# A change to a kernel

A Trainium2 kernel in Tile. Each change is traced through the code before it is run; then its result is given, and at the end why.

## The inputs

From the reference program:

~~~python
kernel_name = 'mk_adj_preln_d2_adj_256_422be1'
~~~

The reference program's inputs, by name, type and shape:

~~~text
x: float32 [64, 256, 256]
adj: float32 [64, 256, 256]
L0_gnn_W: float32 [256, 256]
L0_gnn_b: float32 [256]
L1_gnn_w_se: float32 [3, 256]
L1_gnn_b_se: float32 [3]
L1_gnn_conv1_w: float32 [256, 256, 1]
L1_gnn_bn1_g: float32 [256]
L1_gnn_bn1_b: float32 [256]
L1_gnn_bn1_m: float32 [256]
L1_gnn_bn1_v: float32 [256]
L1_gnn_conv2_w: float32 [256, 256, 17]
L1_gnn_bn2_g: float32 [256]
L1_gnn_bn2_b: float32 [256]
L1_gnn_bn2_m: float32 [256]
L1_gnn_bn2_v: float32 [256]
L1_gnn_w_msg: float32 [256, 256]
L1_gnn_b_msg: float32 [256]
L1_gnn_w_ih: float32 [768, 512]
L1_gnn_b_ih: float32 [768]
L1_gnn_w_hh: float32 [768, 256]
L1_gnn_b_hh: float32 [768]
~~~

## The kernel

This version passes the check below. Parts that the changes do not touch are left out, as marked.

~~~python
from contextlib import ExitStack
import numpy as np
import concourse.bass as bass
import concourse.tile as tile
from concourse import mybir
from concourse.masks import make_identity
from concourse._compat import with_exitstack
FP = mybir.dt.float32
AF = mybir.ActivationFunctionType
ALU = mybir.AluOpType
AX = mybir.AxisListType
PSUM = bass.MemoryType.PSUM
DRAM = bass.MemoryType.DRAM
EPS = 1e-5
TINY = 1.1754944e-38
W32 = 32
ODD = (1, 5, 9, 13, -15, -11, -7, -3)
TWO = (2, 10, -14, -6)
FOUR = (4, -12)
CPLX = (8,) + FOUR + TWO + ODD
SLOT = {f: 2 + 2 * k for k, f in enumerate(CPLX)}
def turn_of(f):
    return 2.0 * np.pi * f / W32
def dft_table(n, tiles):
    tab = np.zeros((128, 2, W32, 9), np.float64)
    p = np.arange(128)
    for b in range(2):
        for k in range(9):
# ... lines 29 to 33 left out
            for f in CPLX:
                a = turn_of(f) * (w % W32)
                tab[:, b, SLOT[f], k] = inside * np.cos(a) / 16.0
                tab[:, b, SLOT[f] + 1, k] = inside * -np.sin(a) / 16.0
    return tab.astype(np.float32)
class Z:
    def __init__(self, t, s, step=1):
        self.both = t[:, s : s + step + 1 : step, :]
        self.re = t[:, s, :]
        self.im = t[:, s + step, :]
def add(e, o, a, b):
    e.tensor_tensor(o, a, b, ALU.add)
def sub(e, o, a, b):
    e.tensor_tensor(o, a, b, ALU.subtract)
R2 = float(np.sqrt(0.5))
class Deferred:
    def __init__(self, tc, engine, tag, steps):
        self.tc, self.engine, self.tag, self.steps = tc, engine, tag, steps
    def __getattr__(self, op):
        def put(*args, **kwargs):
            def go():
                self.tc.keep_in_program_order(getattr(self.engine, op)(*args, **kwargs))
            wide = "2" if len(args[0].shape) > 2 else ""
            self.steps.append((self.tag + wide, go))
        return put
class Pinned:
    def __init__(self, tc, engine):
        self.tc, self.engine = tc, engine
    def __getattr__(self, op):
        def put(*args, **kwargs):
            return self.tc.keep_in_program_order(getattr(self.engine, op)(*args, **kwargs))
        return put
class Paced:
    def __init__(self, g, v):
        self.line, self.room = [], {"g": 0.0, "v": 0.0}
        self.g, self.v = self._end("g", g), self._end("v", v)
    def _end(self, key, engine):
        line = self.line
        class End:
            def __getattr__(self, op):
                def put(*args, **kwargs):
                    o = args[0].shape
                    wide = int(np.prod(o[1:])) // 256
                    cost = {"g": 0.3 + 0.5 * wide, "v": 0.15 + 0.27 * wide}[key]
                    line.append((key, cost, lambda: getattr(engine, op)(*args, **kwargs)))
                return put
        return End()
    def issue(self, v, g):
        for key, us in (("v", v), ("g", g)):
            self.room[key] = min(self.room[key] + us, 3.0)
        while self.line and self.room[self.line[0][0]] > 0.0:
            key, cost, go = self.line.pop(0)
            self.room[key] -= cost
            go()
    def drain(self):
        while self.line:
            self.line.pop(0)[2]()
class Stream:
    COST = {"G": 0.8, "G2": 1.4, "V": 0.5, "V2": 0.9, "A": 0.4, "S": 1.8}
    def __init__(self, steps, ready):
        self.steps, self.ready, self.at = steps, ready, 0
    def done(self):
        return self.at == len(self.steps)
    def issue(self, room):
        last = None
        while not self.done() and self.ready():
            tag, go = self.steps[self.at]
            engine = "G" if tag == "S" else tag[0]
            if room[engine] < self.COST[tag] or {last, engine} == {"V", "G"}:
                return
            room[engine] -= self.COST[tag]
            last = engine
            self.at += 1
            go()
def fft8(v, g, X, A):
    B = list(X)
    steps = []
    def first(m):
        def go():
            add(g, A[m].both, X[m].both, X[m + 4].both)
            sub(g, X[m].both, X[m].both, X[m + 4].both)
        return go
    def left():
        add(g, X[4].both, A[0].both, A[2].both)
        sub(g, A[0].both, A[0].both, A[2].both)
        add(g, X[5].both, A[1].both, A[3].both)
        sub(g, A[1].both, A[1].both, A[3].both)
        add(g, A[2].both, X[4].both, X[5].both)
        sub(g, A[3].both, X[4].both, X[5].both)
        sub(g, X[4].re, A[0].re, A[1].im)
        add(g, X[4].im, A[0].im, A[1].re)
        add(g, X[5].re, A[0].re, A[1].im)
        sub(g, X[5].im, A[0].im, A[1].re)
    def right():
        sub(g, X[6].re, B[1].re, B[1].im)
        add(g, X[6].im, B[1].re, B[1].im)
        add(g, X[7].re, B[3].re, B[3].im)
        sub(g, X[7].im, B[3].re, B[3].im)
        sub(g, A[0].re, B[0].re, B[2].im)
        add(g, A[0].im, B[0].im, B[2].re)
        add(g, A[1].re, B[0].re, B[2].im)
        sub(g, A[1].im, B[0].im, B[2].re)
        sub(g, X[1].re, X[6].re, X[7].re)
        add(g, X[1].im, X[6].im, X[7].im)
        add(g, X[3].re, X[6].re, X[7].re)
        sub(g, X[3].im, X[6].im, X[7].im)
        v.scalar_tensor_tensor(X[0].both, X[1].both, R2, A[0].both, ALU.mult, ALU.add)
        v.scalar_tensor_tensor(X[2].both, X[1].both, -R2, A[0].both, ALU.mult, ALU.add)
        v.scalar_tensor_tensor(X[6].re, X[3].im, -R2, A[1].re, ALU.mult, ALU.add)
        v.scalar_tensor_tensor(X[6].im, X[3].re, R2, A[1].im, ALU.mult, ALU.add)
        v.scalar_tensor_tensor(X[7].re, X[3].im, R2, A[1].re, ALU.mult, ALU.add)
        v.scalar_tensor_tensor(X[7].im, X[3].re, -R2, A[1].im, ALU.mult, ALU.add)
    steps = [first(m) for m in range(4)] + [left, right]
    return steps, (A[2], X[0], X[4], X[6], A[3], X[2], X[5], X[7])
def fft4(g, X, T):
    add(g, T[0].both, X[0].both, X[2].both)
    sub(g, X[0].both, X[0].both, X[2].both)
    add(g, T[1].both, X[1].both, X[3].both)
    sub(g, X[1].both, X[1].both, X[3].both)
    add(g, X[2].both, T[0].both, T[1].both)
    sub(g, X[3].both, T[0].both, T[1].both)
    sub(g, T[0].re, X[0].re, X[1].im)
    add(g, T[0].im, X[0].im, X[1].re)
    add(g, T[1].re, X[0].re, X[1].im)
    sub(g, T[1].im, X[0].im, X[1].re)
    return (X[2], T[0], X[3], T[1])
@with_exitstack
def gnn_kernel(
# ... lines 162 to 169 left out
):
    nc = tc.nc
    B, N, D = x.shape
    P = 128
    KW = conv2_w.shape[2]
    NB = N // P
    DC = D // P
    G = 2
    NR = G * NB
    NG = 8
    WT = N // 16
    GROUPS = B // NG
    assert N == 256 and D == 256 and KW == 17 and B % NG == 0
    dram = ctx.enter_context(tc.tile_pool(name="dram", bufs=1, space=DRAM))
    def scratch(name, shape):
        return dram.tile(shape, FP, tag=name, name=name)
# ... lines 186 to 189 left out
    h1_d = [scratch(f"h1d_{g}", [P, NB * D]) for g in range(B)]
    wf_d = [scratch(f"wfd_{u}", [P, DC, 3 if u else 2, D]) for u in range(16)]
    const = ctx.enter_context(tc.tile_pool(name="const", bufs=1))
    ident = const.tile([P, P], FP, tag="ident", name="ident")
    make_identity(nc, ident)
    wiT = const.tile([P, 2 * DC, 3 * D], FP, tag="wiT", name="wiT")
    whT = const.tile([P, DC, 3 * D], FP, tag="whT", name="whT")
    bn = const.tile([P, 16], FP, tag="bn", name="bn")
    sc = const.tile([P, 2 * DC], FP, tag="sc", name="sc")
    sh = const.tile([P, 2 * DC], FP, tag="sh", name="sh")
    brzB = const.tile([P, 2 * D], FP, tag="brzB", name="brzB")
    bnB = const.tile([P, 2 * D], FP, tag="bnB", name="bnB")
    dft = const.tile([P, 2, W32, 9], FP, tag="dft", name="dft")
    flip = [0]
    def evict(dst, src):
        flip[0] ^= 1
        if flip[0]:
            nc.vector.tensor_copy(dst, src)
        else:
            nc.scalar.copy(dst, src)
    with ExitStack() as one:
        ps = one.enter_context(tc.tile_pool(name="ps", bufs=8, space=PSUM))
        wts = one.enter_context(tc.tile_pool(name="wts", bufs=1))
        io = one.enter_context(tc.tile_pool(name="io", bufs=2))
        work = one.enter_context(tc.tile_pool(name="work", bufs=2))
        small = one.enter_context(tc.tile_pool(name="small", bufs=3))
        taps = one.enter_context(tc.tile_pool(name="taps", bufs=1))
        def bank(name):
            return ps.tile([P, 512], FP, tag="ps", name=name)
        eye = wts.tile([P, NB, N], FP, tag="eye", name="eye")
# ... lines 220 to 222 left out
        mhalf = wts.tile([P, 2 * NR], FP, tag="mhalf", name="mhalf")
        nc.gpsimd.memset(mhalf, -0.5)
        w0T = wts.tile([P, DC, D], FP, tag="w0T", name="w0T")
        w1T = wts.tile([P, DC, D], FP, tag="w1T", name="w1T")
        wmT = wts.tile([P, DC, D], FP, tag="wmT", name="wmT")
        wsT = wts.tile([P, DC, 96], FP, tag="wsT", name="wsT")
        bse = wts.tile([96, 1], FP, tag="bse", name="bse")
        bse2 = wts.tile([96, 1], FP, tag="bse2", name="bse2")
        b0B = wts.tile([P, D], FP, tag="b0B", name="b0B")
        b1B = wts.tile([P, NB, D], FP, tag="b1B", name="b1B")
        bmB = wts.tile([P, NB, D], FP, tag="bmB", name="bmB")
        w2T = [
            taps.tile([P, KW + 1, D], FP, tag=f"w2T{cc}", name=f"w2T_{cc}") for cc in range(DC)
        ]
        Ls = [wts.tile([96, N], FP, tag=f"L{k}", name=f"L_{k}") for k in range(2)]
        Rs = [wts.tile([96, N], FP, tag=f"R{k}", name=f"R_{k}") for k in range(2)]
# ... lines 239 to 242 left out
        prep = prep_stack.enter_context(tc.tile_pool(name="prep", bufs=1))
        def load_part(src, o0, i, tag):
            nat = prep.tile([P, 2, i], FP, tag=f"nat{i}", name=f"nat_{tag}_{o0}", bufs=2)
            nc.sync.dma_start(
                nat, src[o0 * P : (o0 + 2) * P].rearrange("(c p) i -> p c i", p=P)
            )
            return nat
        def turn_part(dst, nat, o0, i, tag, scale=None):
            if scale is not None:
                for k in range(2):
                    nc.scalar.mul(nat[:, k, :], nat[:, k, :], scale[:, o0 + k : o0 + k + 1])
            for i0 in range(0, i // P, 2):
                t = bank(f"t_{tag}_{i0}_{o0}")
                for q in range(2):
                    for k in range(2):
                        nc.tensor.transpose(
                            t[:, (q * 2 + k) * P : (q * 2 + k + 1) * P],
                            nat[:, k, (i0 + q) * P : (i0 + q + 1) * P],
                            ident,
                        )
                evict(
                    dst[:, i0 : i0 + 2, o0 * P : (o0 + 2) * P],
                    t.rearrange("p (q m) -> p q m", q=2),
                )
        def taps_load(hold, oc):
            w2n = prep.tile([P, D, KW], FP, tag="w2n", name=f"w2n_{oc}")
            nc.gpsimd.dma_start(w2n, conv2_w[oc * P : (oc + 1) * P])
            hold[oc] = w2n
        def taps_scale(hold, oc, part):
            w = hold[oc][:, part * 64 : (part + 1) * 64, :]
            nc.scalar.mul(w, w, sc[:, DC + oc : DC + oc + 1])
        def taps_part(hold, oc, cc, k0):
            n = min(4, KW - k0)
            t = bank(f"t_w2_{oc}_{cc}_{k0}")
            for k in range(n):
                nc.tensor.transpose(
                    t[:, k * P : (k + 1) * P],
                    hold[oc][:, cc * P : (cc + 1) * P, k0 + k],
                    ident,
                )
# ... lines 283 to 286 left out
        def gate_biases():
            bi = prep.tile([P, 2 * D], FP, tag="bi", name="bi")
            bh = prep.tile([P, 2 * D], FP, tag="bh", name="bh")
            nc.sync.dma_start(bi, b_ih[0 : 2 * D].partition_broadcast(P))
            nc.sync.dma_start(bh, b_hh[0 : 2 * D].partition_broadcast(P))
            nc.vector.tensor_tensor(brzB, bi, bh, ALU.add)
            nc.vector.tensor_tensor(brzB[:, D:], brzB[:, D:], brzB[:, 0:D], ALU.subtract)
            nc.sync.dma_start(bnB[:, 0:D], b_ih[2 * D : 3 * D].partition_broadcast(P))
            nc.sync.dma_start(bnB[:, D:], b_hh[2 * D : 3 * D].partition_broadcast(P))
            nc.sync.dma_start(dft, nc.inline_tensor(dft_table(N, WT), name="dft_c").ap())
        def norms_and_small():
            rows = prep.tile([16, P], FP, tag="rows", name="rows")
# ... lines 299 to 305 left out
            ve = prep.tile([P, 4], FP, tag="ve", name="ve")
            nc.vector.tensor_scalar(ve, bn[:, 12:16], EPS, None, ALU.add)
            rs = prep.tile([P, 4], FP, tag="rs", name="rs")
            nc.gpsimd.tensor_tensor(rs, ve, mhalf[:, :4], ALU.pow)
            nc.vector.tensor_tensor(sc, bn[:, 0:4], rs, ALU.mult)
            ms = prep.tile([P, 4], FP, tag="ms", name="ms")
            nc.vector.tensor_tensor(ms, bn[:, 8:12], sc, ALU.mult)
            nc.vector.tensor_tensor(sh, bn[:, 4:8], ms, ALU.subtract)
            ones = prep.tile([P, P], FP, tag="ones", name="ones")
            nc.vector.memset(ones, 1.0)
            dg = prep.tile([P, DC, P], FP, tag="dg", name="dg")
# ... lines 317 to 324 left out
            wsn = prep.tile([3, D], FP, tag="wsn", name="wsn")
# ... lines 326 to 345 left out
        hold = {}
# ... lines 347 to 354 left out
        nat = {}
        def gate_load(tag, src, o0, i):
            nat[tag, o0] = load_part(src, o0, i, tag)
        for tag, src, dst, i in (("wi", w_ih, wiT, 2 * D), ("wh", w_hh, whT, D)):
# ... lines 359 to 367 left out
        def filter_steps(cc, e, tmp, tmp2):
# ... lines 369 to 374 left out
            def store(steps, f, z):
                def go():
                    u = 1 + CPLX.index(f)
                    s = spec.tile([P, 3, D], FP, tag="st", name=f"st_{cc}_{u}", bufs=2)
                    pin = tc.keep_in_program_order
                    pin(nc.scalar.copy(s[:, 0, :], z.re))
                    pin(nc.gpsimd.tensor_tensor(s[:, 1, :], z.im, z.re, ALU.subtract))
                    pin(nc.gpsimd.tensor_tensor(s[:, 2, :], z.im, z.re, ALU.add))
                    nc.sync.dma_start(wf_d[u][:, cc], s)
                steps.append(("S", go))
# ... lines 385 to 390 left out
            def two_in():
                X = [Z(tmp, 0), Z(tmp, 2), Z(tmp, 4), Z(tmp, 6)]
# ... lines 393 to 406 left out
            def two_out():
                X = [Z(tmp, 0), Z(tmp, 2), Z(tmp, 4), Z(tmp, 6)]
                T = [Z(e, 8), Z(e, 10)]
                for f, z in zip(TWO, fft4(g, X, T)):
                    store(even, f, z)
# ... lines 412 to 426 left out
            def eight():
# ... lines 428 to 433 left out
                def go():
                    s = spec.tile([P, 2, D], FP, tag="st", name=f"st_{cc}_0", bufs=2)
                    pin = tc.keep_in_program_order
                    pin(nc.gpsimd.tensor_tensor(s[:, 0, :], e[:, 0, :], e[:, 1, :], ALU.add))
                    pin(nc.gpsimd.tensor_tensor(s[:, 1, :], e[:, 0, :], e[:, 1, :], ALU.subtract))
                    nc.sync.dma_start(wf_d[0][:, cc], s)
# ... lines 440 to 442 left out
            X = [Z(w, k, 8) for k in range(8)]
            A = [Z(tmp2, 2 * k) for k in range(4)]
            def rotated(z, angle, k):
                c, s = float(np.cos(angle)), float(np.sin(angle))
                a.mul(tmp2[:, k, :], z.im, s)
                a.mul(tmp2[:, k + 1, :], z.im, c)
                v.scalar_tensor_tensor(z.im, z.re, s, tmp2[:, k + 1, :], ALU.mult, ALU.add)
                v.scalar_tensor_tensor(z.re, z.re, c, tmp2[:, k, :], ALU.mult, ALU.subtract)
# ... lines 451 to 459 left out
        def load(g):
            xt = io.tile([P, NR, D], FP, tag="x", name=f"x_{g}", bufs=4)
            nc.sync.dma_start(xt, x[g : g + G].rearrange("b (c p) d -> p (b c) d", p=P))
            at = io.tile([P, NR, N], FP, tag="adj", name=f"adj_{g}", bufs=3)
            nc.sync.dma_start(at, adj[g : g + G].rearrange("b (c p) d -> p (b c) d", p=P))
            st[g].update(both=(xt, at))
            for b in range(G):
                rb = slice(b * NB, (b + 1) * NB)
                st[g + b].update(xt=xt[:, rb, :], at=at[:, rb, :])
        pin = tc.keep_in_program_order
        def row_moments(g):
            xt, _ = st[g]["both"]
            mv = small.tile([P, NR, 2], FP, tag="mv0", name=f"mv0_{g}", bufs=1)
            for r in range(NR):
                s6 = small.tile([P, 6], FP, tag="st", name=f"st0_{g}_{r}")
                pin(nc.vector.bn_stats(s6, xt[:, r, :]))
                pin(nc.vector.bn_aggr(mv[:, r, :], s6))
            st[g].update(mv=mv)
        def degrees(g):
            _, at = st[g]["both"]
            mv = st[g]["mv"]
            deg = small.tile([P, NR], FP, tag="deg", name=f"deg_{g}", bufs=1)
            pin(nc.vector.tensor_reduce(deg, at, AX.X, ALU.add))
            base = small.tile([P, 2 * NR], FP, tag="base", name=f"base_{g}", bufs=1)
            pin(nc.vector.tensor_scalar(base[:, :NR], deg, 1.0, TINY, ALU.add, ALU.max))
            pin(nc.vector.tensor_scalar(base[:, NR:], mv[:, :, 1], EPS, None, ALU.add))
            pn = small.tile([P, 2 * NR], FP, tag="pn", name=f"pn_{g}", bufs=1)
            pin(nc.vector.tensor_scalar(pn[:, :NR], deg, 1.0, 0.0, ALU.add, ALU.is_gt))
            pin(nc.vector.tensor_scalar(pn[:, NR:], mv[:, :, 0], -1.0, None, ALU.mult))
            st[g].update(base=base, pn=pn)
        def factors(g):
            base, pn = st[g]["base"], st[g]["pn"]
            pw = small.tile([P, 2 * NR], FP, tag="pw", name=f"pw_{g}")
            pin(nc.gpsimd.tensor_tensor(pw, base, mhalf, ALU.pow))
            dis = small.tile([P, NR], FP, tag="dis", name=f"dis_{g}")
            pin(nc.gpsimd.tensor_tensor(dis, pw[:, :NR], pn[:, :NR], ALU.mult))
            rsd = small.tile([P, NR], FP, tag="rsd", name=f"rsd_{g}")
            pin(nc.gpsimd.tensor_tensor(rsd, pw[:, NR:], dis, ALU.mult))
            nmr = small.tile([P, NR], FP, tag="nmr", name=f"nmr_{g}")
            pin(nc.gpsimd.tensor_tensor(nmr, pn[:, NR:], rsd, ALU.mult))
            st[g].update(rsd=rsd, nmr0=nmr, dis0=dis)
        def layer0_in(g):
            xt, _ = st[g]["both"]
            rsd, nmr, dis = st[g]["rsd"], st[g]["nmr0"], st[g]["dis0"]
            hs = work.tile([P, NR, D], FP, tag="hs", name=f"hs_{g}")
            for r in range(NR):
                pin(nc.scalar.activation(
                    hs[:, r, :], xt[:, r, :], AF.Relu,
                    bias=nmr[:, r : r + 1], scale=rsd[:, r : r + 1],
                ))
            for b in range(G):
                rb = slice(b * NB, (b + 1) * NB)
                st[g + b].update(hs=hs[:, rb, :], dis=dis[:, rb])
        def turn_adj(g):
            s = st[g]
            t = bank(f"at_{g}").rearrange("p (c i) -> p c i", c=NB)
            for jc in range(NB):
                for ic in range(NB):
                    nc.tensor.transpose(
                        t[:, jc, ic * P : (ic + 1) * P], s["at"][:, ic, jc * P : (jc + 1) * P], ident
                    )
            s["adjT"] = work.tile([P, NB, N], FP, tag="adjT", name=f"adjT_{g}", bufs=5)
            nc.scalar.copy(s["adjT"], t)
            s["adjH"] = work.tile([P, NB, N], FP, tag="adjH", name=f"adjH_{g}")
            nc.gpsimd.tensor_tensor(s["adjH"], s["adjT"], eye, ALU.add)
        def aggregate(g):
            s = st[g]
            t = bank(f"ag_{g}").rearrange("p (c i) -> p c i", c=DC)
            for fc in range(DC):
                for jc in range(NB):
                    nc.tensor.matmul(
                        t[:, fc, :], s["hs"][:, jc, fc * P : (fc + 1) * P], s["adjH"][:, jc, :],
                        start=(jc == 0), stop=(jc == NB - 1),
                    )
            s["aggT"] = work.tile([P, DC, N], FP, tag="aggT", name=f"aggT_{g}")
            nc.scalar.copy(s["aggT"], t)
        def project(g):
# ... lines 537 to 544 left out
            x2 = work.tile([P, NB, D], FP, tag="x2", name=f"x2_{g}")
            mv = small.tile([P, NB, 2], FP, tag="mv1", name=f"mv1_{g}")
            for ib in range(NB):
                pre = small.tile([P, D], FP, tag="pre", name=f"pre_{g}_{ib}", bufs=2)
# ... lines 549 to 554 left out
                s6 = small.tile([P, 6], FP, tag="st", name=f"st1_{g}_{ib}")
                nc.vector.bn_stats(s6, x2[:, ib, :])
                nc.vector.bn_aggr(mv[:, ib, :], s6)
            nc.sync.dma_start(x2_d[g].rearrange("(c p) d -> p c d", p=P), x2)
            rs = small.tile([P, NB], FP, tag="rs", name=f"rs_{g}")
            ve = small.tile([P, NB], FP, tag="ve", name=f"ve_{g}")
            nc.vector.tensor_scalar(ve, mv[:, :, 1], EPS, None, ALU.add)
            nm = small.tile([P, NB], FP, tag="nm", name=f"nm_{g}")
            nc.vector.tensor_scalar(nm, mv[:, :, 0], -1.0, None, ALU.mult)
            nc.gpsimd.tensor_tensor(rs, ve, mhalf[:, :NB], ALU.pow)
            nmr = small.tile([P, NB], FP, tag="nmr1", name=f"nmr1_{g}")
            nc.gpsimd.tensor_tensor(nmr, nm, rs, ALU.mult)
            s.update(x2=x2, nmr=nmr, rs=rs)
        def norm(g):
            s = st[g]
            x2, nmr, rs = s["x2"], s["nmr"], s["rs"]
            h2 = work.tile([P, NB, D], FP, tag="h2", name=f"h2_{g}", bufs=3)
            for ib in range(NB):
                nc.scalar.activation(
                    h2[:, ib, :], x2[:, ib, :], AF.Relu,
                    bias=nmr[:, ib : ib + 1], scale=rs[:, ib : ib + 1],
                )
            nc.sync.dma_start(
                h2_d[g // NG][(g % NG) * N : (g % NG + 1) * N].rearrange("(c p) d -> p c d", p=P),
                h2,
            )
            s["h2"] = h2
        def turn_h(g):
# ... lines 583 to 591 left out
            s["hT"] = work.tile([P, DC, N], FP, tag="h2T", name=f"h2T_{g}")
            nc.vector.tensor_copy(s["hT"], t)
            nc.sync.dma_start(hT_d[g].rearrange("p (c n) -> p c n", c=DC), s["hT"])
        def embed(g):
            s = st[g]
# ... lines 597 to 602 left out
            L, R = Ls[g % 2], Rs[g % 2]
            nc.vector.tensor_scalar(R[0:32, :], t[0:32, :N], bse[0:32, :], None, ALU.add)
            nc.vector.tensor_scalar(
                L[0:32, :], t[0:32, :N], 2.0, bse2[0:32, :], ALU.mult, ALU.add
# ... lines 607 to 609 left out
        def to_rows(g, wT, bias, tag, bufs):
# ... lines 611 to 618 left out
            o = work.tile([P, NB, D], FP, tag=tag, name=f"{tag}o_{g}", bufs=bufs)
            nc.vector.tensor_tensor(o, t, bias, ALU.add)
            nc.scalar.activation(o, o, AF.Relu)
            return o
        def conv1(g):
            h1 = to_rows(g, w1T, b1B, "c1", 2)
            nc.sync.dma_start(h1_d[g].rearrange("p (c d) -> p c d", c=NB), h1)
        def messages(g):
            st[g]["msg"] = to_rows(g, wmT, bmB, "ms", 2)
        def distance(g):
            s = st[g]
            L, R = Ls[g % 2], Rs[g % 2]
            t = bank(f"di_{g}").rearrange("p (c i) -> p c i", c=NB)
            for mc in range(NB):
                nc.tensor.matmul(
                    t[:, mc, :], L[:, mc * P : (mc + 1) * P], R, start=True, stop=True
                )
            e = work.tile([P, NB, N], FP, tag="e", name=f"e_{g}")
            nc.scalar.activation(e, t, AF.Exp)
            s["aT"] = work.tile([P, NB, N], FP, tag="aT", name=f"aT_{g}")
            nc.gpsimd.tensor_tensor(s["aT"], e, s["adjT"], ALU.mult)
        def pass_messages(g):
# ... lines 641 to 648 left out
            xn = work.tile([P, DC, N], FP, tag="xnT", name=f"xnT_{g}")
            nc.scalar.copy(xn, t)
            nc.sync.dma_start(xn_d[g].rearrange("p (c n) -> p c n", c=DC), xn)
            s.clear()
        load(0)
        turn_part(w0T, load_part(w0, 0, D, "w0"), 0, D, "w0")
        nc.sync.dma_start(b0B, b0.partition_broadcast(P))
        turn_adj(0)
        row_moments(0)
# ... lines 658 to 663 left out
        for n in range(B + 3):
# ... lines 665 to 674 left out
            if n % G == 0 and n + G < B:
                degrees(n + G)
                factors(n + G)
            room = {"G": 5.0, "V": 2.2, "A": 1.6}
            for stream in streams:
                stream.issue(room)
            if n >= 3:
                pass_messages(n - 3)
# ... lines 683 to 696 left out
            if n == 1:
                turn_part(w1T, nat1, 0, D, "w1", scale=sc[:, 0:DC])
            if 2 <= n <= B + 1:
                distance(n - 2)
                conv1(n - 2)
            if n >= 2 and later:
                for go in later[:3]:
                    go()
                later = later[3:]
                if not later:
                    prep_stack.close()
                    spec = one.enter_context(tc.tile_pool(name="spec", bufs=1))
                    e = spec.tile([P, 16, D], FP, tag="e", name="fe")
                    tmp = spec.tile([P, 8, D], FP, tag="tmp", name="ftmp")
                    tmp2 = spec.tile([P, 8, D], FP, tag="tmp2", name="ftmp2")
                    (e0, o0), (e1, o1) = (filter_steps(cc, e, tmp, tmp2) for cc in range(DC))
                    folds = 18
                    even0 = Stream(e0, lambda: True)
                    odd0 = Stream(o0, lambda: even0.at >= folds)
                    even1 = Stream(e1, even0.done)
                    odd1 = Stream(o1, lambda: even1.at >= folds and odd0.done())
                    streams = [even0, odd0, even1, odd1]
        assert streams and all(stream.done() for stream in streams)
    ps_m = ctx.enter_context(tc.tile_pool(name="ps_m", bufs=3, space=PSUM))
    ps_gate = ctx.enter_context(tc.tile_pool(name="ps_gate", bufs=2, space=PSUM))
    stream = ctx.enter_context(tc.tile_pool(name="stream", bufs=3))
    big = ctx.enter_context(tc.tile_pool(name="big", bufs=1))
    io2 = ctx.enter_context(tc.tile_pool(name="io2", bufs=2))
    sm2 = ctx.enter_context(tc.tile_pool(name="sm2", bufs=2))
    pe, act, vec, pool = (
        Pinned(tc, e) for e in (nc.tensor, nc.scalar, nc.vector, nc.gpsimd)
    )
    due = []
    paced = Paced(pool, vec)
    def after(beats, go):
        due.append([beats, go])
    def beat(us, v=0.0, g=0.0):
        now = []
        for d in list(due):
            d[0] -= 1
            if d[0] < 0:
                now.append(d[1])
                due.remove(d)
        for go in now:
            go()
        paced.issue(us - v, us - g)
    H1 = 4
    h1s = {}
    def h1_load(q, g):
        h1 = io2.tile([P, NB, D], FP, tag="h1l", name=f"h1l_{q}_{g}", bufs=H1)
        nc.sync.dma_start(h1, h1_d[q * NG + g].rearrange("p (c d) -> p c d", c=NB))
        h1s[q, g] = h1
    def spectra(q):
        Xf = big.tile([P, W32, DC, NG * WT], FP, tag="Xf", name=f"Xf_{q}")
        def keep(g, cb, t):
            act.copy(Xf[:, :, cb, g * WT : (g + 1) * WT], t)
        for g in range(NG):
            h1 = h1s.pop((q, g))
            for cb in range(DC):
                t = ps_m.tile([P, W32, WT], FP, tag="m", name=f"df_{q}_{g}_{cb}")
                for nb in range(NB):
                    pe.matmul(
                        t[:, :, 7 * nb : 7 * nb + 9],
                        h1[:, nb, cb * P : (cb + 1) * P],
                        dft[:, nb],
                        start=(nb == 0), stop=(nb == NB - 1), skip_group_check=True,
                    )
                beat(0.97)
                keep(g, cb, t)
            if g + H1 < NG:
                h1_load(q, g + H1)
        return Xf
    def sums(q, u, Xf):
        f = SLOT[CPLX[u - 1]]
        xs = stream.tile([P, DC, P], FP, tag="xs", name=f"xs_{q}_{u}", bufs=4)
        add(pool, xs, Xf[:, f], Xf[:, f + 1])
        return xs
    def product(q, u, Xf, xs, U):
        wf = stream.tile([P, DC, 3 if u else 2, D], FP, tag="wf", name=f"wf_{q}_{u}")
        nc.sync.dma_start(wf, wf_d[u])
        o = (
            Xf.rearrange("p s c w -> p s (c w)")[:, 2 * u : 2 * u + 2, :] if u < 8
            else U[:, 2 * u - 16 : 2 * u - 14, :]
        )
        def real(dst, src, k):
            for cb in range(DC):
                pe.matmul(
                    dst, src[:, cb, :], wf[:, cb, k, :], start=(cb == 0), stop=(cb == DC - 1)
                )
        t = ps_m.tile([P, 2, D], FP, tag="m", name=f"y_{q}_{u}")
        if u == 0:
            for s in range(2):
                real(t[:, s, :], Xf[:, s], s)
            after(1, lambda: act.copy(o, t))
            beat(1.7)
            return
        f = SLOT[CPLX[u - 1]]
        real(t[:, 0, :], Xf[:, f + 1], 2)
        real(t[:, 1, :], Xf[:, f], 1)
        k32 = sm2.tile([P, 2, D], FP, tag="k32", name=f"k32_{q}_{u}")
        after(1, lambda: act.copy(k32, t))
        beat(1.7)
        t1 = ps_m.tile([P, 2 * D], FP, tag="m", name=f"y1_{q}_{u}")
        real(t1[:, 0:D], xs, 0)
        def out_parts():
            sub(vec, o[:, 0, :], t1[:, 0:D], k32[:, 0, :])
            add(vec, o[:, 1, :], t1[:, 0:D], k32[:, 1, :])
        after(1, out_parts)
        beat(0.9)
    def inverse_even(q, Ue, y):
        v, g = paced.v, paced.g
        S = lambda k: Ue[:, k, :]
        H = fft4(g, [Z(Ue, 8), Z(Ue, 10), Z(Ue, 12), Z(Ue, 14)], [Z(y, 0), Z(y, 2)])
        add(g, y[:, 4, :], S(0), S(1))
        sub(g, y[:, 5, :], S(0), S(1))
        Y8 = Z(Ue, 2)
        add(g, y[:, 8, :], y[:, 4, :], Y8.re)
        sub(g, y[:, 10, :], y[:, 4, :], Y8.re)
        sub(g, y[:, 9, :], y[:, 5, :], Y8.im)
        add(g, y[:, 11, :], y[:, 5, :], Y8.im)
        K0, K1 = Z(Ue, 0), Z(Ue, 2)
        add(g, K0.both, Z(Ue, 4).both, Z(Ue, 6).both)
        sub(g, K1.both, Z(Ue, 4).both, Z(Ue, 6).both)
        sub(g, S(4), K1.re, K1.im)
        add(g, S(5), K1.re, K1.im)
        e8 = [None] * 8
        for k, val, s in ((0, K0.re, 1.0), (1, S(4), R2), (2, K0.im, -1.0), (3, S(5), -R2)):
            v.scalar_tensor_tensor(y[:, 12 + k, :], val, -s, y[:, 8 + k, :], ALU.mult, ALU.add)
            v.scalar_tensor_tensor(y[:, 8 + k, :], val, s, y[:, 8 + k, :], ALU.mult, ALU.add)
            e8[k], e8[k + 4] = y[:, 8 + k, :], y[:, 12 + k, :]
        tw = {}
        for i in (1, 3, 2):
            a = 2.0 * np.pi * i / 16
            c, s = float(np.cos(a)), float(np.sin(a))
            k = {1: 4, 3: 6, 2: 0}[i]
            v.scalar_tensor_tensor(S(k), H[i].re, c / s, H[i].im, ALU.mult, ALU.subtract)
            v.scalar_tensor_tensor(S(k + 1), H[i].im, c / s, H[i].re, ALU.mult, ALU.add)
            tw[i] = (S(k), s)
            tw[i + 4] = (S(k + 1), -s)
        tw[0] = (H[0].re, 1.0)
        tw[4] = (H[0].im, -1.0)
        for i in range(8):
            val, s = tw[i]
            v.scalar_tensor_tensor(y[:, i, :], val, s, e8[i], ALU.mult, ALU.add)
            v.scalar_tensor_tensor(y[:, i + 8, :], val, -s, e8[i], ALU.mult, ALU.add)
    def inverse_odd(q, where, y, i0):
        v = paced.v
        for i, z in list(enumerate(where))[i0 : i0 + 4]:
            if i == 0:
                add(v, y[:, 0, :], y[:, 0, :], z.re)
                sub(v, y[:, 8, :], y[:, 8, :], z.im)
                continue
            a = 2.0 * np.pi * i / 32
            c, s = float(np.cos(a)), float(np.sin(a))
            t = sm2.tile([P, 2, D], FP, tag="tw", name=f"tw_{q}_{i}")
            v.scalar_tensor_tensor(t[:, 0, :], z.re, c / s, z.im, ALU.mult, ALU.subtract)
            v.scalar_tensor_tensor(t[:, 1, :], z.im, c / s, z.re, ALU.mult, ALU.add)
            v.scalar_tensor_tensor(y[:, i, :], t[:, 0, :], s, y[:, i, :], ALU.mult, ALU.add)
            v.scalar_tensor_tensor(
                y[:, i + 8, :], t[:, 1, :], -s, y[:, i + 8, :], ALU.mult, ALU.add
            )
    def residual(q, i0, y):
        src = h2_d[q].rearrange("(p i) d -> p i d", i=16)
        hr = io2.tile([P, 4, D], FP, tag="hr", name=f"hr_{q}_{i0}", bufs=1)
        nc.sync.dma_start(hr, src[:, i0 : i0 + 4, :])
        add(paced.g, y[:, i0 : i0 + 4, :], y[:, i0 : i0 + 4, :], hr)
    def finish_conv(q, y):
        xcT = big.tile([P, DC, NG * WT, 16], FP, tag="xcT", name=f"xcT_{q}")
        for i0 in (0, 8, 4, 12):
            for oc in range(DC):
                t = ps_m.tile([P, 4, P], FP, tag="m", name=f"yt_{q}_{i0}_{oc}")
                for i in range(4):
                    pe.transpose(
                        t[:, i, :], y[:, i0 + i, oc * P : (oc + 1) * P], ident
                    )
                beat(0.4)
                act.activation(
                    xcT[:, oc, :, i0 : i0 + 4], t.rearrange("p i g -> p g i"), AF.Relu,
                    bias=sh[:, DC + oc : DC + oc + 1],
                )
        return xcT
    RC, ZC = slice(0, D), slice(D, 2 * D)
    W1 = [whT[:, 0], whT[:, 1], wiT[:, DC]]
    W2 = [wiT[:, 0], wiT[:, 1], wiT[:, DC + 1]]
    T1, T2, T3, T4 = (
        big.tile([P, 3, D], FP, tag=f"T{k}", name=f"T{k}") for k in range(1, 5)
    )
    def gate_weights():
        g = paced.g
        for k in range(3):
            sub(g, T1[:, k], W1[k][:, ZC], W1[k][:, RC])
            sub(g, T2[:, k], W2[k][:, ZC], T1[:, k])
            sub(g, T3[:, k], W2[k][:, ZC], W1[k][:, ZC])
            sub(g, T4[:, k], W2[k][:, RC], T2[:, k])
    def gate_inputs(q, g):
        n = q * NG + g
        ld = {"n": n, "q": q, "g": g}
        ld["hx"] = hx = io2.tile([P, 2 * DC, N], FP, tag="hx", name=f"hx_{n}")
        nc.sync.dma_start(hx[:, 0:DC], hT_d[n].rearrange("p (c n) -> p c n", c=DC))
        nc.sync.dma_start(hx[:, DC:], xn_d[n].rearrange("p (c n) -> p c n", c=DC))
        return ld
    def gate_rows(ld):
        n, q, g = ld["n"], ld["q"], ld["g"]
        ld["h2"] = h2 = io2.tile([P, NB, D], FP, tag="h2l", name=f"h2l_{n}")
        nc.sync.dma_start(
            h2, h2_d[q][g * N : (g + 1) * N].rearrange("(c p) d -> p c d", p=P)
        )
        ld["x2"] = x2 = io2.tile([P, NB, D], FP, tag="x2l", name=f"x2l_{n}")
        nc.sync.dma_start(x2, x2_d[n].rearrange("(c p) d -> p c d", p=P))
    def gate_parts(ld, xcT):
        n, hx = ld["n"], ld["hx"]
# ... lines 908 to 911 left out
        S1, S2, S3, S4 = (
            sm2.tile([P, 3, P], FP, tag=f"S{k}", name=f"S{k}_{n}", bufs=1 + (k < 3))
# ... lines 914 to 923 left out
        def s12():
            add(vec, S1[:, 0:DC], hx[:, 0:DC, tok[1]], xc[:, :, ctok[1]])
            add(vec, S1[:, DC], hx[:, DC, tok[1]], hx[:, DC + 1, tok[1]])
            sub(vec, S2, S1, hx[:, 0:3, tok[0]])
        def s34():
            sub(pool, S4[:, 0:DC], xc[:, :, ctok[0]], S2[:, 0:DC])
            sub(pool, S4[:, DC], hx[:, DC + 1, tok[0]], S2[:, DC])
            sub(pool, S3, hx[:, 0:3, tok[0]], hx[:, 0:3, tok[1]])
        return s12, s34
    def three(dst, A, W, start):
        for k in range(3):
            pe.matmul(
                dst, A[k], W[k], start=(start and k == 0), stop=(k == 2), skip_group_check=True
            )
    def parts(S):
        return [S[:, k] for k in range(3)]
    def copied(ld, src, tag):
        ld[tag] = t = sm2.tile([P, D], FP, tag=tag, name=f"{tag}_{ld['n']}", bufs=1)
        act.copy(t, src)
    banks = {}
    def bank_of(tag):
        k = banks.get(tag, 0)
        banks[tag] = k + 1
        t = ps_gate.tile([P, 2 * D], FP, tag=tag, name=f"{tag}_{k}", bufs=1 + (tag == "n"))
        if tag == "n":
            act.copy(t, bnB)
        elif tag == "ta":
            act.copy(t[:, RC], brzB[:, RC])
        else:
            act.copy(t[:, ZC], brzB[:, ZC])
        return t
    ready = {}
    def gates_n(ld, nb):
        pn = ready.pop(("n", nb))
        for off, pairs in (
            (D, list(zip(ld["A1"][nb][:DC], (whT[:, c] for c in range(DC))))),
            (0, [(ld["A1"][nb][DC], wiT[:, DC])]
             + list(zip(ld["A2"][nb], (wiT[:, 0], wiT[:, 1], wiT[:, DC + 1])))),
        ):
            for k, (a, w) in enumerate(pairs):
                pe.matmul(
                    pn[:, off : off + D], a, w[:, 2 * D :],
                    start=False, stop=(k == len(pairs) - 1), skip_group_check=True,
                )
        ld[f"pn{nb}"] = pn
    def gates_out(ld, nb):
        n, h2, x2, pn, rz = ld["n"], ld["h2"], ld["x2"], ld[f"pn{nb}"], ld["rz"][nb]
        uu = sm2.tile([P, D], FP, tag="u", name=f"u_{n}_{nb}")
        nn = sm2.tile([P, D], FP, tag="nn", name=f"nn_{n}_{nb}")
        df, ot = h2[:, nb, :], x2[:, nb, :]
        def inner():
            vec.scalar_tensor_tensor(uu, rz[:, RC], 1.0, pn[:, D:], ALU.add, ALU.mult)
            vec.scalar_tensor_tensor(uu, uu, 0.5, pn[:, 0:D], ALU.mult, ALU.add)
        def outer():
            act.activation(nn, uu, AF.Tanh)
            ready["n", nb] = bank_of("n")
        def plain():
            pool.tensor_tensor(df, df, nn, ALU.subtract)
            pool.tensor_tensor(ot, ot, nn, ALU.add)
        def scaled():
            vec.scalar_tensor_tensor(df, rz[:, ZC], 1.0, df, ALU.add, ALU.mult)
            vec.scalar_tensor_tensor(ot, df, 0.5, ot, ALU.mult, ALU.add)
            if nb == NB - 1:
                nc.sync.dma_start(out[n].rearrange("(c p) d -> p c d", p=P), x2)
        after(1, inner)
        after(2, outer)
        after(3, plain)
        after(5, scaled)
    def gates(ld, between, nxt):
        n = ld["n"]
        ta, tc_ = ready.pop("ta"), ready.pop("tc")
        tb = ps_gate.tile([P, 2 * D], FP, tag="tb", name=f"tb_{n}", bufs=1)
        rz = [
            sm2.tile([P, 2 * D], FP, tag=f"rz{k}", name=f"rz_{n}_{k}", bufs=1) for k in range(NB)
        ]
        ld["rz"] = rz
        three(ta[:, RC], ld["A1"][0], [w[:, RC] for w in W1], False)
        after(1, lambda: copied(ld, ta[:, RC], "p1"))
        beat(1.3)
        three(tb[:, RC], ld["A2"][0], [w[:, RC] for w in W2], True)
        after(2, lambda: add(vec, rz[0][:, RC], ld["p1"], tb[:, RC]))
        beat(1.3)
        three(tb[:, ZC], ld["A2"][1], parts(T4), True)
        beat(1.3)
        three(tc_[:, ZC], parts(ld["S1"]), parts(T1), False)
        after(1, lambda: copied(ld, tc_[:, ZC], "p5"))
        beat(1.3)
        between[0]()
        three(ta[:, RC], parts(ld["S2"]), parts(T2), False)
        after(1, lambda: copied(ld, ta[:, RC], "u2"))
        beat(1.3)
        three(tc_[:, ZC], parts(ld["S4"]), [w[:, ZC] for w in W2], False)
        def first_rows():
            add(vec, rz[0][:, ZC], ld["u2"], tc_[:, ZC])
            act.activation(rz[0], rz[0], AF.Tanh, scale=0.5)
            ready["tc"] = bank_of("tc")
        after(1, first_rows)
        beat(1.3)
        gate_rows(ld)
        gates_n(ld, 0)
        gates_out(ld, 0)
        beat(2.6, v=0.5)
        three(ta[:, RC], parts(ld["S3"]), parts(T3), False)
        def second_rows():
            copied(ld, ta[:, RC], "u3")
            ready["ta"] = bank_of("ta")
            add(vec, rz[1][:, RC], ld["u3"], tb[:, ZC])
            add(pool, rz[1][:, ZC], ld["u3"], ld["p5"])
        after(1, second_rows)
        after(2, lambda: act.activation(rz[1], rz[1], AF.Tanh, scale=0.5))
        beat(1.3, v=0.8)
        between[1]()
        gates_n(ld, 1)
        gates_out(ld, 1)
        if nxt is not None:
            after(0, nxt[0])
            after(1, nxt[1])
        beat(2.6, v=1.3, g=1.5)
    LEAD = 4
    AHEAD = 3
    order = list(range(8)) + [8 + m for m in (0, 4, 1, 5, 2, 6, 3, 7)]
    for tag, bufs in (("ta", 1), ("tc", 1), ("n", 2)):
        for k in range(bufs):
            t = ps_gate.tile([P, 2 * D], FP, tag=tag, name=f"first_{tag}_{k}", bufs=bufs)
            pe.matmul(t, ident, brzB, start=True, stop=True)
    ready["ta"], ready["tc"] = bank_of("ta"), bank_of("tc")
    for nb in range(NB):
# ... lines 1051 to 1053 left out
    Xf = spectra(0)
    xs = {u: sums(0, u, Xf) for u in range(1, AHEAD)}
    gate_weights()
    prev, ld, nxt = None, None, None
    def step(q, k):
        if q == GROUPS or k >= 16:
            return
        if k + AHEAD < 16:
            xs[order[k + AHEAD]] = sums(q, order[k + AHEAD], Xf)
        product(q, order[k], Xf, xs.pop(order[k], None), U)
        if k == 7:
            after(1, lambda: inverse_even(q, Xf.rearrange("p s c w -> p s (c w)"), y))
        if k > 8 and k % 2:
            after(1, steps[(k - 9) // 2])
        if k in (9, 10, 11, 12):
            after(1, lambda: residual(q, 4 * (k - 9), y))
        if k == 15:
            for go in tail:
                after(1, go)
    for q in range(GROUPS + 1):
        if q < GROUPS:
            U = big.tile([P, 24, D], FP, tag="U", name=f"U_{q}")
            y = big.tile([P, 16, D], FP, tag="yy", name=f"yy_{q}")
            Xs = [Z(U, 2 * m) for m in range(8)]
            As = [Z(U, 16 + 2 * m) for m in range(4)]
            steps, where = fft8(paced.v, paced.v, Xs, As)
            tail = [
                steps[4], steps[5],
                lambda q=q, w=where, y=y: inverse_odd(q, w, y, 0),
                lambda q=q, w=where, y=y: inverse_odd(q, w, y, 4),
            ]
        if prev is not None:
            ld = gate_inputs(q - 1, 0)
            for k, go in enumerate(gate_parts(ld, prev)):
                after(2 + k, go)
        for k in range(LEAD):
            step(q, k)
        for g in range(NG):
            k = LEAD + 2 * g
            if prev is None:
                step(q, k)
                step(q, k + 1)
            else:
                ahead, nxt = None, None
                if g + 1 < NG:
                    ahead = gate_inputs(q - 1, g + 1)
                    nxt = gate_parts(ahead, prev)
                gates(ld, (lambda: step(q, k), lambda: step(q, k + 1)), nxt)
                ld = ahead
            if q + 1 < GROUPS and g >= NG - H1:
                h1_load(q + 1, g - NG + H1)
        if q < GROUPS:
            if q + 1 < GROUPS:
                Xf = spectra(q + 1)
                xs = {u: sums(q + 1, u, Xf) for u in range(1, AHEAD)}
            while due:
                beat(0.0)
            paced.drain()
            prev = finish_conv(q, y)
    while due:
        beat(0.0)
_INS = [
    "x", "adj", "L0_gnn_W", "L0_gnn_b",
    "L1_gnn_w_se", "L1_gnn_b_se",
    "L1_gnn_conv1_w", "L1_gnn_bn1_g", "L1_gnn_bn1_b", "L1_gnn_bn1_m", "L1_gnn_bn1_v",
    "L1_gnn_conv2_w", "L1_gnn_bn2_g", "L1_gnn_bn2_b", "L1_gnn_bn2_m", "L1_gnn_bn2_v",
    "L1_gnn_w_msg", "L1_gnn_b_msg", "L1_gnn_w_ih", "L1_gnn_b_ih", "L1_gnn_w_hh", "L1_gnn_b_hh",
]
_OUTS = [((64, 256, 256), "float32")]
def kernel(**inputs):
# ... lines 1124 to 1130 left out
    for name in _INS:
        a = _np.ascontiguousarray(inputs[name])
        arrays[f"in_{name}_dram"] = a
        args.append(nc.dram_tensor(f"in_{name}_dram", a.shape, _mybir.dt.from_np(a.dtype), kind="ExternalInput").ap())
    for i, (shape, dtype) in enumerate(_OUTS):
        dt = _mybir.dt.from_np(_np.dtype(dtype))
        args.append(nc.dram_tensor(f"out_{i}_dram", shape, dt, kind="ExternalOutput").ap())
    with _tile.TileContext(nc) as tc:
        gnn_kernel(tc, *args)
    r = _run(nc, [arrays], core_ids=[0])
    return r.results[0]["out_0_dram"]
~~~

## The check

Each version is built for the chip and then run in the instruction-level simulator with its race detector on. The run must end, and the outputs must be finite and agree with the reference within bounds. A version can fail by a data race, a semaphore race, a deadlock, NaN or inf, wrong values, a read of memory that it has not written, or a refusal by the build. The simulator fills memory that was never written with NaN and refuses most reads of bytes that still belong to an earlier tile. Tile gives a tile its slot at its first write; tiles of one tag take their slots in the order in which the code first writes them, while other ready work may be reordered; a deadlock over slots is found when the kernel is built.

## Change 1, to the kernel above

~~~diff
--- before.py
+++ after.py
@@ -74,13 +74,13 @@
                 def put(*args, **kwargs):
                     o = args[0].shape
                     wide = int(np.prod(o[1:])) // 256
-                    cost = {"g": 0.3 + 0.5 * wide, "v": 0.15 + 0.27 * wide}[key]
+                    cost = {"g": 0.3 + 0.6 * wide, "v": 0.15 + 0.35 * wide}[key]
                     line.append((key, cost, lambda: getattr(engine, op)(*args, **kwargs)))
                 return put
         return End()
     def issue(self, v, g):
         for key, us in (("v", v), ("g", g)):
-            self.room[key] = min(self.room[key] + us, 3.0)
+            self.room[key] = min(self.room[key] + us, 1.0)
         while self.line and self.room[self.line[0][0]] > 0.0:
             key, cost, go = self.line.pop(0)
             self.room[key] -= cost
@@ -739,7 +739,7 @@
                 due.remove(d)
         for go in now:
             go()
-        paced.issue(us - v, us - g)
+        paced.issue(0.55 * us - v, 0.4 * us - g)
     H1 = 4
     h1s = {}
     def h1_load(q, g):
@@ -985,10 +985,10 @@
             vec.scalar_tensor_tensor(ot, df, 0.5, ot, ALU.mult, ALU.add)
             if nb == NB - 1:
                 nc.sync.dma_start(out[n].rearrange("(c p) d -> p c d", p=P), x2)
-        after(1, inner)
-        after(2, outer)
-        after(3, plain)
-        after(5, scaled)
+        after(2, inner)
+        after(3, outer)
+        after(4, plain)
+        after(6, scaled)
     def gates(ld, between, nxt):
         n = ld["n"]
         ta, tc_ = ready.pop("ta"), ready.pop("tc")
@@ -1014,15 +1014,15 @@
         beat(1.3)
         three(tc_[:, ZC], parts(ld["S4"]), [w[:, ZC] for w in W2], False)
         def first_rows():
-            add(vec, rz[0][:, ZC], ld["u2"], tc_[:, ZC])
             act.activation(rz[0], rz[0], AF.Tanh, scale=0.5)
             ready["tc"] = bank_of("tc")
-        after(1, first_rows)
+        after(1, lambda: add(vec, rz[0][:, ZC], ld["u2"], tc_[:, ZC]))
+        after(2, first_rows)
         beat(1.3)
         gate_rows(ld)
         gates_n(ld, 0)
         gates_out(ld, 0)
-        beat(2.6, v=0.5)
+        beat(2.6, v=0.2)
         three(ta[:, RC], parts(ld["S3"]), parts(T3), False)
         def second_rows():
             copied(ld, ta[:, RC], "u3")
@@ -1030,15 +1030,15 @@
             add(vec, rz[1][:, RC], ld["u3"], tb[:, ZC])
             add(pool, rz[1][:, ZC], ld["u3"], ld["p5"])
         after(1, second_rows)
-        after(2, lambda: act.activation(rz[1], rz[1], AF.Tanh, scale=0.5))
-        beat(1.3, v=0.8)
+        after(3, lambda: act.activation(rz[1], rz[1], AF.Tanh, scale=0.5))
+        beat(1.3, v=0.4)
         between[1]()
         gates_n(ld, 1)
         gates_out(ld, 1)
         if nxt is not None:
             after(0, nxt[0])
             after(1, nxt[1])
-        beat(2.6, v=1.3, g=1.5)
+        beat(2.6, v=0.8, g=0.7)
     LEAD = 4
     AHEAD = 3
     order = list(range(8)) + [8 + m for m in (0, 4, 1, 5, 2, 6, 3, 7)]
@@ -1067,6 +1067,7 @@
             after(1, steps[(k - 9) // 2])
         if k in (9, 10, 11, 12):
             after(1, lambda: residual(q, 4 * (k - 9), y))
+        if k==15: print("k15",len(paced.line))
         if k == 15:
             for go in tail:
                 after(1, go)
@@ -1108,7 +1109,7 @@
                 xs = {u: sums(q + 1, u, Xf) for u in range(1, AHEAD)}
             while due:
                 beat(0.0)
-            paced.drain()
+            print("LINE",q,len(paced.line)); paced.drain()
             prev = finish_conv(q, y)
     while due:
         beat(0.0)
~~~

### Trace

1. Hunks, in order.
- `Paced._end` costs rise: a 256-wide op goes from 0.8 to 0.9 on "g" and from 0.42 to 0.5 on "v", and a 512-wide op on "g" goes from 1.3 to 1.5.
- `Paced.issue` caps saved room at 1.0 in place of 3.0.
- `beat` feeds `0.55 * us - v` and `0.4 * us - g`. These three alter when queued ops on `Xf`, `U`, `y`, `T1..T4` enter the program.
- `gates_out` delays become 2, 3, 4, 6 (tiles `uu`, `nn`, `rz`, PSUM tag "n").
- `first_rows` is split: its add stays at 1 and the tanh with `bank_of("tc")` moves to 2.
- The tanh on `rz[1]` moves from 2 to 3, and the v/g arguments of three beats shrink.
- Two prints are added, before the tail and before `paced.drain()`.

2. Gate delays, tightest case: q == GROUPS, where `between` adds no beats. One `gates` call then has nine beats, b1 to b9. An entry `after(n)` made before beat j runs at beat j+n.
- The `rz[0]` ZC add is registered before b6 and runs at b7. `first_rows` runs at b8.
- `inner` for nb 0 is registered before b7 and runs at b9, after the tanh.
- `second_rows` is registered before b8 and runs at b9, so `ready["ta"]` exists before the next `ready.pop("ta")`. `ready["tc"]` exists from b8.
- The `rz[1]` tanh runs at b2 of the next call. `inner` for nb 1, registered before b9, also runs at that b2. `for d in list(due)` keeps append order and the tanh was appended first. This closes.

3. Is a popped key or a single buffer met too early?
- `outer` for nb 0 runs at b1 of the next call and for nb 1 at b3, both before the `gates_n` that pops them.
- `scaled` for nb 0 runs at b4 of the next call. The next `rz0` tile (bufs=1) is first written by the add registered with `after(2)` before b2, also at b4. `scaled` is older in `due`, so the read of the old tile comes first.
- `scaled` for nb 1 runs at b6, before the next `rz1` write at b9.
- `bank_of("tc")` at b8 follows the last read of the old `tc_` at b7.

With `between` beats present there are more beats per call and no margin shrinks. The delay hunks close.

4. Does the slower `paced` line still empty where the program relies on it? `Xf` is `big.tile(..., tag="Xf")` in a pool with `bufs=1`. `inverse_even(q, Xf.rearrange(...), y)` queues ops that read and write the old `Xf` under the name `Ue`. The new tile is first written in `spectra(q + 1)` by `act.copy(Xf[:, :, cb, ...], t)`, and this stands before `paced.drain()`. So every `Ue` op must leave the line before that call. Only pacing secures this.

5. Count for q = 0, where `prev is None`. `gate_weights` queues 3 * 4 = 12 ops of width 256 on "g" at 0.9 each, which is 10.8.

`inverse_even` then queues on "g":
- `fft4`: six `both` ops at 1.5 (9.0) and four singles at 0.9 (3.6), giving 12.6.
- `y[4]`, `y[5]`: 1.8. `y[8..11]`: 3.6.
- `K0.both`, `K1.both`: 3.0. `S(4)`, `S(5)`: 1.8.

The sum is 22.8. Together with `gate_weights` it is 33.6, and the last "g" op to touch `Ue` stands at the end of that sum.

6. Supply of "g" room. Product 0 has `beat(1.7)`; the other fifteen have 1.7 + 0.9 = 2.6. That gives 40.7 us over k = 0..15, and at 0.4 this is 16.3. The start adds at most 1.0, the cap, saved while the line was empty in `spectra(0)`. One op may overdraw by less than 1.5. Issued cost at the end of step 15 is therefore below 18.8, against 33.6. Steps with k = 16 to 19 return at once and add no beat. Any idle time under the cap only lowers the figure.

With 10.8 spent on `gate_weights`, fewer than 8.0 units of `inverse_even` have gone. The line still stands inside its first `fft4` on `Z(Ue, 8)` to `Z(Ue, 14)` when `spectra(1)` begins. The old rates gave about 40 units on "g" against roughly 29, so the passing code was clear there.

7. Does `spectra(1)` supply the rest? Its sixteen `beat(0.97)` give 15.5 us, or 6.2 on "g". The total is below 1.0 + 16.3 + 6.2 + 1.5 = 25.0, still under 33.6. About 8 units or more remain after it: the `K0`, `K1`, `S(4)`, `S(5)` ops on `Ue` are certainly among them, since after 10.8 only 14.2 is left, less than the 18.0 that precedes `K0`.

8. What do late ops on the old `Xf` meet? The next line is `xs = {u: sums(q + 1, u, Xf) ...}`, with `add(pool, xs, Xf[:, f], Xf[:, f + 1])` on the new `Xf`. Then `while due: beat(0.0)` and `paced.drain()` put the remaining "g" ops on `Ue` on `pool`. Both go through `Pinned`, thus `keep_in_program_order`, on the same engine. The edges are:
- the first `act.copy` into `Xf_1` needs the single slot, which is freed only after every accessor of `Xf_0`;
- the `K0.both` op on `pool` is such an accessor and is pinned after `sums(1, 1, Xf)`;
- `sums(1, 1, Xf)` reads `Xf_1`, so it waits for the `act.copy`.

The ring is closed: copy, release, late `pool` op, `sums`, copy. No reordering is allowed on the pinned engine to break it.

9. Might this surface instead as a read of another tile's bytes? The release is made from all accessors of a tile, and the slot is given at the first write, when the program is scheduled. The old tile keeps its slot while an accessor is outstanding, so its bytes are not handed over early. The cycle over slots is met in the build, before any value is computed.

10. Remaining places. The prints only read `len(paced.line)`. The tail, `residual` and `inverse_odd` ops touch `U`, `y`, `hr` and `tw`, and they drain before `finish_conv`. Outside `gate_weights`, `T1..T4` are read only from q = 1, after the first drain. The left-out lines (in `gate_parts` among others) do not bear on the ring.

11. Weighing. The delay changes hold. The pacing change leaves `inverse_even` in the line across the rewrite of the one-slot `Xf`, with margins of more than 8 units, and pinned `pool` order turns this into a cycle already at q = 0. The forecast is a deadlock over slots, found when the kernel is built.

Verdict before the run: it deadlocks (chance of passing: 4 in 100).

### Result

The version deadlocked.

~~~text
DeadlockException: Deadlock detected!
Tile hr_0_4_8709 (needed by I-8710, InstDMACopy from kernel.py::861) is waiting for a slot of tag 'hr' of pool 'io2' (bufs=1); all of that tag's slots are held by hr_0_0_8691.
Tile hx_2_9220 (needed by I-9221, InstDMACopy from kernel.py::895) is waiting for a slot of tag 'hx' of pool 'io2' (bufs=2); all of that tag's slots are held by hx_0_9038, hx_1_9107.
Tile h2l_2_9416 (needed by I-9417, InstDMACopy from kernel.py::901) is waiting for a slot of tag 'h2l' of pool 'io2' (bufs=2); all of that tag's slots are held by h2l_0_9160, h2l_1_9286.
Tile x2l_2_9418 (needed by I-9419, InstDMACopy from kernel.py::905) is waiting for a slot of tag 'x2l' of pool 'io2' (bufs=2); all of that tag's slots are held by x2l_0_9162, x2l_1_9288.
Tile Xf_1_8785 (needed by I-8792, InstTensorCopy from kernel.py::64) is waiting for a slot of tag 'Xf' of pool 'big' (bufs=1); all of that tag's slots are held by Xf_0_8432.
Tile df_1_1_1_8810 (needed by I-8811, InstMatmult from kernel.py::64) is waiting for a slot of tag 'm' of pool 'ps_m' (bufs=3); all of that tag's slots are held by df_1_0_0_8786, df_1_0_1_8793, df_1_1_0_8806.
Tile h1l_1_5_8814 (needed by I-8815, InstDMACopy from kernel.py::747) is waiting for a slot of tag 'h1l' of pool 'io2' (bufs=4); all of that tag's slots are held by h1l_1_1_8779, h1l_1_2_8781, h1l_1_3_8783, h1l_1_4_8804.
Tile wf_1_3_9093 (needed by I-9094, InstDMACopy from kernel.py::776) is waiting for a slot of tag 'wf' of pool 'stream' (bufs=3); all of that tag's slots are held by wf_1_0_9047, wf_1_1_9056, wf_1_2_9074.
If the tiles on a line above must be live at the same time, raise bufs= for their tag or give some of them another tag.
  line 1139, in kernel: with _tile.TileContext(nc) as tc:
~~~

## Trying a fix

Steps 4 to 8 found this ring: `Xf_1_8785` waits for the one slot held by `Xf_0_8432`, whose last `inverse_even` ops still sit in `paced.line`. The repair issues that backlog before `spectra(q + 1)` first writes the new tile, leaving the new rates alone.

~~~diff
--- before.py
+++ after.py
@@ -1106,4 +1106,5 @@
         if q < GROUPS:
             if q + 1 < GROUPS:
+                paced.drain()
                 Xf = spectra(q + 1)
                 xs = {u: sums(q + 1, u, Xf) for u in range(1, AHEAD)}
~~~

`inverse_even` enters the line during step 8 at the latest, so the drain puts every op on the old `Xf` ahead of its successor's first write and `sums`. What remains in `due` touches `U` and `y`, not `Xf`. Each drained op has its producers issued earlier. No tile is added. The four `hr` loads still share one slot, but their adds were queued behind `inverse_even` before too, and no add waits for a later load. A hidden fault in the gate delays is the remaining risk. Chance of passing: 91 in 100.

The patched version passed the check.

The build and the check pass, so the ring is gone; the patched version was not run on a chip. The patch cures the fault but adds more order than needed: the drain also issues queued `U` and residual ops that close no ring. It gives up spreading this backlog over the beats of `spectra`. In the forecast, "What remains in `due` touches `U` and `y`" is false from q = 1: by then the `U` and `y` entries have run, and what remains are gate entries such as `scaled`, none on `Xf`.

## Why change 1 failed

The rule is in the code: with `bufs=1`, a late pool op on the old tile, pinned behind a pool reader of the new one, waits for its own completion. Only pacing protected these lines before the change. At q = 0, from the queueing of `inverse_even` to `spectra`, the old rates granted "g" 3.0 of saved room and 18.2 from steps 9 to 15, against 20.0 needed, and the beats inside `spectra` gave 15.5 more. The patched version secures the order by `paced.drain()` ahead of `spectra(q + 1)`, whatever the rates.

On a chip. The build stops while the instructions are being ordered, so no program exists and nothing reaches a chip.

The trace in hindsight. Steps 5 to 8 decided it, and the result bears out their cycle. Step 4 holds a false claim, and step 6 measures a margin wrongly. Step 4: "every `Ue` op must leave the line before that call". At q = 0, where the ring was found, only the pool ops must, and only before the `sums` that follow; ops issued by the beats inside `spectra`, or later on `vec`, close no ring. Step 6 is right that the passing code was clear there, but "about 40 units on "g" against roughly 29" does not show the margin: much of the 40 was lost while the line stood empty. The usable room was 21.2 against 20.0, since the 0.9 of the queueing beat falls on a full cap. The delay hunks, which steps 2 and 3 closed, passed together with the patch and were not tested alone.

To carry over. When a change slows the release of queued ops, total their cost against the room granted before the next tile of a one-slot tag is written or read on the same pinned engine. Count beats inside the refilling call too, and drop room lost to the cap.
